# A change to a kernel

A Trainium2 kernel in raw Bass. Each change is traced through the code before it is run; then its result is given, and at the end why.

## The inputs

From the reference program:

~~~python
kernel_name = 'mk_seq_postln_d1_jaxref_r8_cdbf9e'
_drawn_inputs = setup_inputs
def setup_inputs(seed: int=0):
    np.random.seed(seed)
    _w = jnp.asarray
    def _L0_attn_setup():
        import jax, jax.numpy as jnp
        import numpy as np
        N_HEADS = 16
        HEAD_DIM = 64
        DIM = 128
        BATCH = 2
        SEQ = 256
        key = jax.random.key(seed)
        ks = jax.random.split(key, 6)
        hd = N_HEADS * HEAD_DIM
        scale_in = 1.0 / np.sqrt(DIM)
        scale_out = 1.0 / np.sqrt(hd)
        return {'x': jax.random.normal(ks[0], (BATCH, SEQ, DIM), dtype=jnp.float32), 'Wq': jax.random.normal(ks[1], (DIM, hd), dtype=jnp.float32) * scale_in, 'Wk': jax.random.normal(ks[2], (DIM, hd), dtype=jnp.float32) * scale_in, 'Wv': jax.random.normal(ks[3], (DIM, hd), dtype=jnp.float32) * scale_in, 'Wo': jax.random.normal(ks[4], (hd, DIM), dtype=jnp.float32) * scale_out, 'bo': jnp.zeros((DIM,), dtype=jnp.float32)}
    _L0_attn_in = _L0_attn_setup()
    def _L0_ffn_setup():
        import jax, jax.numpy as jnp
        import numpy as np
        TOP_K = 2
        key = jax.random.key(seed)
        k1, k2, k3, k4 = jax.random.split(key, 4)
        B, S, H, F, E = (2, 256, 128, 352, 8)
        hidden_states = jax.random.normal(k1, (B, S, H), dtype=jnp.float32)
        wqkv = jax.random.normal(k2, (3 * E, H), dtype=jnp.float32) * 0.02
        w1 = jax.random.normal(k3, (E, 2 * F, H), dtype=jnp.float32) * 0.02
        w2 = jax.random.normal(k4, (E, H, F), dtype=jnp.float32) * 0.02
        return {'hidden_states': hidden_states, 'wqkv': wqkv, 'w1': w1, 'w2': w2}
    _L0_ffn_in = _L0_ffn_setup()
    _d = {'L0_attn_x': _L0_attn_in['x'], 'L0_attn_Wq': _L0_attn_in['Wq'], 'L0_attn_Wk': _L0_attn_in['Wk'], 'L0_attn_Wv': _L0_attn_in['Wv'], 'L0_attn_Wo': _L0_attn_in['Wo'], 'L0_attn_bo': _L0_attn_in['bo'], 'L0_ffn_wqkv': _L0_ffn_in['wqkv'], 'L0_ffn_w1': _L0_ffn_in['w1'], 'L0_ffn_w2': _L0_ffn_in['w2']}
    _x0 = _d['L0_attn_x']
    _d['L0_attn_x'] = jax.random.normal(jax.random.fold_in(jax.random.key(seed), 1), (2, 1024, 128), dtype=_x0.dtype)
    del _x0
    return _d
def setup_inputs(seed=0):
    import zlib
    import numpy as np
    out = dict(_drawn_inputs(seed))
    spreads = {'L0_attn_bo': (0.0, 0.1)}
    factors = {'L0_ffn_wqkv': 8.0, 'L0_ffn_w1': 8.0, 'L0_ffn_w2': 8.0}
    for name, (base, spread) in spreads.items():
        noise = np.random.default_rng([zlib.crc32(name.encode()), seed]).standard_normal(out[name].shape)
        drawn = base * np.exp(spread * noise) if base else spread * noise
        out[name] = jnp.asarray(drawn.astype(out[name].dtype))
    for name, factor in factors.items():
        out[name] = (out[name] * factor).astype(out[name].dtype)
    return out
~~~

## The kernel

This version passes the check below. Parts that the changes do not touch are left out, as marked.

~~~python
from contextlib import ExitStack
import concourse.bass as bass
from concourse import mybir
ALU = mybir.AluOpType
ACT = mybir.ActivationFunctionType
AX = mybir.AxisListType
F32 = mybir.dt.float32
F32R = mybir.dt.float32r
F16 = mybir.dt.float16
P = 128
B, S, D = 2, 1024, 128
H, HD = 16, 64
E, F = 8, 352
T = B * S // P
TB = S // P
PAIRS = B * H // 2
VW = 2 * HD + 1
EPS = 1e-5
SCALE = HD ** -0.5
EXP_BIAS = 4.0
V_TOP = 32768.0
POOL_COLS = 832
CH = 8
PCH = 2 * CH
LEAD_S = 3
LEAD_M = 14
PRO_MISC = 9
MISC = 10
F_CHUNKS = [(0, 128), (128, 128), (256, 96)]
def load_and_values(nc, io, mem):
    with ExitStack() as ctx:
        sb = lambda name, shape, dt: ctx.enter_context(nc.sbuf_tensor(name, shape, dt))
        sem = lambda name: ctx.enter_context(nc.semaphore(name))
# ... lines 34 to 40 left out
        vps = ctx.enter_context(nc.psum_tensor("vps", [P, 2, 2, 512], F32))
# ... lines 42 to 47 left out
        block = ctx.enter_context(nc.Block())
        @block.sync
        def _(sp):
            sp.dma_start(xT[:], io["xT"]).then_inc(s_xT, 16)
            sp.dma_start(wv[:], io["Wv"]).then_inc(s_wv, 16)
            sp.dma_start(mem["y"][:], io["x"].rearrange("b (t p) d -> p (b t) d", p=P)).then_inc(s_x, 16)
            sp.dma_start(bo[:], io["bo"].rearrange("(a d) -> a d", a=1).broadcast_to([P, D])).then_inc(s_bo, 16)
            for t in range(T):
                sp.wait_ge(s_vhi, 2 * t + 2)
                sp.wait_ge(s_vlo, 2 * t + 2)
                b, i = divmod(t, TB)
                dst = io["v_dram"][b * H // 2:(b + 1) * H // 2, :, i, :].rearrange("j p c -> p j c")
                sp.dma_start(dst, vt[:, t % 2].rearrange("p (j a) c -> p j (a c)", a=2)).then_inc(s_vout[t % 2], 16)
            for k in range(2):
                sp.wait_ge(s_vout[k], 16 * T // 2)
        @block.gpsimd
        def _(pool):
            nc.gpsimd.memset(mem["ident"][:], 0.0).then_inc(s_zero, 1)
            pool.wait_ge(s_zero, 1)
            nc.gpsimd.affine_select(out=mem["ident"][:], in_=mem["ident"][:], compare_op=ALU.not_equal, fill=1.0,
                                    base=0, pattern=[[-1, P]], channel_multiplier=1).then_inc(s_ident, 1)
            pool.wait_ge(s_top, 2)
            nc.gpsimd.partition_all_reduce(alltops[:], tops[:], P, bass.bass_isa.ReduceOp.max).then_inc(s_alltop, 1)
            pool.wait_ge(s_ident, 1)
# ... lines 72 to 99 left out
        def _(act):
            act.wait_ge(s_bound, 3)
            act.wait_ge(s_ones, 1)
            for t in range(T):
                if t >= 2:
                    act.wait_ge(s_vout[t % 2], 16 * (t // 2))
                for h in range(2):
                    act.wait_ge(s_vps, 2 * t + h + 1)
                    part = vt[:, t % 2, h * H // 2:(h + 1) * H // 2, :]
                    nc.scalar.activation(part[:, :, 0:HD], vps[:, t % 2, h, :].rearrange("p (h c) -> p h c", c=HD),
                                         ACT.Copy, scale=mem["vscale"][:, 0:1]).then_inc(s_vhi, 1)
        @block.tensor
        def _(pe):
            pe.wait_ge(s_xT, 16)
            pe.wait_ge(s_wv, 16)
            for t in range(T):
                for h in range(2):
                    if t >= 2:
                        pe.wait_ge(s_vlo, 2 * (t - 2) + h + 1)
                    nc.tensor.matmul(vps[:, t % 2, h, :], xT[:, t * P:(t + 1) * P], wv[:, h * 512:(h + 1) * 512],
                                     start=True, stop=True).then_inc(s_vps, 1)
def attention(nc, io, mem):
    with ExitStack() as ctx:
        sb = lambda name, shape, dt: ctx.enter_context(nc.sbuf_tensor(name, shape, dt))
        sem = lambda name: ctx.enter_context(nc.semaphore(name))
# ... lines 125 to 140 left out
        sps = ctx.enter_context(nc.psum_tensor("sps", [P, 2, 1024], F32))
        mps = ctx.enter_context(nc.psum_tensor("mps", [P, 1024], F32))
        ops = ctx.enter_context(nc.psum_tensor("ops", [P, 512], F32))
        misc = ctx.enter_context(nc.psum_tensor("misc", [P, 512], F32))
        O = ops[:, 0:4 * (HD + 1)].rearrange("p (q c) -> p q c", c=HD + 1)
# ... lines 146 to 148 left out
        s_exp, s_hi = sem("s_exp"), sem("s_hi")
        s_mx, s_subv, s_used, s_oevac = sem("s_mx"), sem("s_subv"), sem("s_used"), sem("s_oevac")
        s_rec, s_init, s_subp = sem("s_rec"), sem("s_init"), sem("s_subp")
        block = ctx.enter_context(nc.Block())
# ... lines 153 to 217 left out
        def _(pe):
# ... lines 219 to 250 left out
            def turn_maxima(a, job, items):
                pe.wait_ge(s_mx, items)
                pe.wait_ge(s_used, job)
                nc.tensor.transpose(misc[0:TB, 0:P], mx[:, a, :], mem["ident"][:]).then_inc(s_misc, 1)
            def turn_output(par, half, job, units):
                pe.wait_ge(s_oevac, units)
                pe.wait_ge(s_used, job)
                for q in range(4):
                    mm = nc.tensor.transpose(misc[:, q * P:(q + 1) * P], mem["ao"][:, par, 4 * half + q, :],
                                             mem["ident"][:])
                mm.then_inc(s_misc, 1)
            def project_output(par, job, loads):
                pe.wait_ge(s_wo, loads)
                pe.wait_ge(s_used, job)
                for q in range(4):
                    mm = nc.tensor.matmul(misc[:, q * P:(q + 1) * P], aoT[:, q, :], mem["wo"][:, par, :],
                                          start=True, stop=True)
                mm.then_inc(s_misc, 1)
            def values(par, a, c, n, pair):
                half, kk = divmod(c, CH // 2)
# ... lines 271 to 277 left out
                for kt in range(2):
                    v = vbuf[:, par, 2 * kk + kt, a, :]
                    for q in range(4):
# ... lines 281 to 285 left out
                        mm = nc.tensor.matmul(O[:, q, :], pl[:, buf, w], v[:, 0:HD + 1], start=False,
                                              stop=(kk == CH // 2 - 1 and kt == 1 and q == 3), skip_group_check=True)
                mm.then_inc(s_pv, 1)
            for pair in range(2):
                for k in range(4):
# ... lines 291 to 332 left out
        @block.scalar
        def _(act):
            def exps(c, n):
                act.wait_ge(s_scores, n + 1)
                buf = q = n if c is None else c
                nc.scalar.activation(p32[:, q % 4, :], sps[:, buf % 2, :], ACT.Exp, bias=EXP_BIAS, scale=SCALE)
                nc.scalar.activation(ph[:, q % 4, :], sps[:, buf % 2, :], ACT.Exp, bias=EXP_BIAS, scale=SCALE).then_inc(s_exp, 1)
            def send_max(par, a, jobs, sent):
                act.wait_ge(s_used, jobs)
                if sent is not None:
                    act.wait_ge(s_negm, sent)
                act.dma_start(q_lm[HD:HD + 1, par, a, :].bitcast(F32),
                              negm[:, a, :].bitcast(F32)).then_inc(s_negm, 16)
            def round_piece(k, job, spread):
                if spread is not None and k == 0:
                    for a in range(2):
                        act.wait_ge(s_head[a], spread)
                act.wait_ge(s_misc, job + 1)
                nc.scalar.copy(hi[:, k // 2, k % 2 * 512:(k % 2 + 1) * 512], misc[:]).then_inc(s_hi, 1)
            for pair in range(2):
                for k in range(4):
# ... lines 354 to 358 left out
            with act.Fori(0, PAIRS // 2) as it:
                for par in range(2):
                    pp = it * 2 + par
                    for s in range(PCH):
# ... lines 363 to 368 left out
                        if s == 10:
                            send_max(1 - par, 0, PRO_MISC + MISC * pp + MISC, 32 * pp + 32)
            act.wait_ge(s_negm, 16 * (2 * PAIRS + 1))
        @block.gpsimd
        def _(pool):
            def low_parts(c, n):
                pool.wait_ge(s_exp, n + 1)
                nc.gpsimd.tensor_tensor(pl[:, c % 4, 0:POOL_COLS], p32[:, c % 4, 0:POOL_COLS],
                                        ph[:, c % 4, 0:POOL_COLS], ALU.subtract).then_inc(s_subp, 1)
            low_parts(0, 0)
            low_parts(1, 1)
            low_parts(2, 2)
            with pool.Fori(0, PAIRS * PCH // 4) as it:
                for s in range(4):
                    low_parts(s + LEAD_S, it * 4 + s + LEAD_S)
        @block.vector
        def _(dve):
            def reduce_max(slot, qt, item):
                dve.wait_ge(s_maxmm, item + 1)
                nc.vector.tensor_reduce(mx[:, slot, qt:qt + 1], mps[:], AX.X, ALU.max).then_inc(s_mx, 1)
            def low_parts(c, n):
                dve.wait_ge(s_exp, n + 1)
                nc.vector.tensor_tensor(pl[:, c % 4, POOL_COLS:], p32[:, c % 4, POOL_COLS:],
                                        ph[:, c % 4, POOL_COLS:], ALU.subtract).then_inc(s_subv, 1)
            def rest_of_piece(k, job, pieces):
                dve.wait_ge(s_hi, pieces)
                cols = slice(k % 2 * 512, (k % 2 + 1) * 512)
                nc.vector.tensor_tensor(lo[:, k // 2, cols], misc[:], hi[:, k // 2, cols],
                                        ALU.subtract).then_inc(s_used, 1)
            def negate_maxima(a, job, sent):
                if sent is not None:
                    dve.wait_ge(s_negm, sent)
                dve.wait_ge(s_misc, job + 1)
                nc.vector.tensor_scalar(negm[:, a, :], misc[0:TB, 0:P], -1.0, None, ALU.mult).then_inc(s_used, 1)
            def take_turned(job):
                dve.wait_ge(s_misc, job + 1)
                nc.vector.tensor_scalar(aoT[:].rearrange("p q t -> p (q t)"), misc[:], mem["vinv"][:, 0:1], None,
                                        ALU.mult).then_inc(s_used, 1)
            def add_output(batch, half, job):
                dve.wait_ge(s_misc, job + 1)
                y = mem["y"][:, bass.ds(batch * TB + 4 * half, 4), :]
                nc.vector.tensor_tensor(y, misc[:].rearrange("p (q d) -> p q d", q=4), y, ALU.add).then_inc(s_used, 1)
            def normalise(par, a, half, unit):
                dve.wait_ge(s_pv, 4 * unit + 4)
                nc.vector.reciprocal(rec[:], O[:, :, HD]).then_inc(s_rec, 1)
                dve.wait_ge(s_rec, unit + 1)
                nc.vector.tensor_tensor(mem["ao"][:, par, 4 * half:4 * half + 4, a * HD:(a + 1) * HD], O[:, :, 0:HD],
                                        rec[:].unsqueeze(2).broadcast_to([P, 4, HD]),
                                        ALU.mult).then_inc(s_oevac, 1)
            nc.vector.memset(k_h1[HD:HD + 1].bitcast(F32), 1.0).then_inc(s_init, 1)
            nc.vector.memset(mem["ao"][:, 1], 0.0).then_inc(s_oevac, 1)
# ... lines 420 to 455 left out
def norm_and_gates(nc, io, mem):
    with ExitStack() as ctx:
        sb = lambda name, shape, dt: ctx.enter_context(nc.sbuf_tensor(name, shape, dt))
        sem = lambda name: ctx.enter_context(nc.semaphore(name))
        sq = sb("sq", [P, T, D], F32)
        st = sb("st", [P, 6, T], F32)
        wg = sb("wg", [P, 3 * E], F32)
        mixed = sb("mixed", [P, T, 3 * E], F32)
        prod = sb("prod", [P, T, E, E], F32)
        pv = sb("pv", [P, T, E, E], F32)
        g = sb("g", [P, 12, T, E], F32)
        one = sb("one", [P, 8, T], F32)
        rank = sb("rank", [P, E], F32)
        tps = ctx.enter_context(nc.psum_tensor("tps", [P, 2, 512], F32))
        gps = ctx.enter_context(nc.psum_tensor("gps", [P, 512], F32))
        s_wg, s_chain, s_sq, s_root = sem("s_wg"), sem("s_chain"), sem("s_sq"), sem("s_root")
        s_x1, s_turn, s_copied, s_mixed = sem("s_x1"), sem("s_turn"), sem("s_copied"), sem("s_mixed")
        s_shift, s_exp = sem("s_shift"), sem("s_exp")
        block = ctx.enter_context(nc.Block())
        @block.sync
        def _(sp):
            sp.dma_start(wg[:], io["wqkvT"]).then_inc(s_wg, 16)
            sp.wait_ge(s_wg, 16)
        @block.tensor
        def _(pe):
            pe.wait_ge(s_x1, 1)
            for t in range(T):
                if t >= 8 and t % 4 == 0:
                    pe.wait_ge(s_copied, t // 4 - 1)
                tr = nc.tensor.transpose(tps[:, t // 4 % 2, t % 4 * P:(t % 4 + 1) * P], mem["y"][:, t, :],
                                         mem["ident"][:])
                if t % 4 == 3:
                    tr.then_inc(s_turn, 1)
            pe.wait_ge(s_wg, 16)
            for t in range(T):
                if t % 4 == 0:
                    pe.wait_ge(s_copied, t // 4 + 1)
                mm = nc.tensor.matmul(gps[:, t * 3 * E:(t + 1) * 3 * E], mem["x1T"][:, t * P:(t + 1) * P], wg[:],
                                      start=True, stop=True)
            mm.then_inc(s_mixed, 1)
        @block.scalar
        def _(act):
            layer_norm_act(nc, act, mem["y"], sq, st, s_chain, s_sq, s_root)
            for k in range(T // 4):
                act.wait_ge(s_turn, k + 1)
                nc.scalar.copy(mem["x1T"][:, k * 512:(k + 1) * 512], tps[:, k % 2, :]).then_inc(s_copied, 1)
            act.wait_ge(s_shift, 1)
            nc.scalar.activation(prod[:], prod[:], ACT.Exp).then_inc(s_exp, 1)
            act.wait_ge(s_shift, 2)
            nc.scalar.activation(one[:, 2, :], one[:, 1, :], ACT.Exp).then_inc(s_exp, 1)
        @block.vector
        def _(dve):
            steps = [0]
            def then(ins):
                steps[0] += 1
                ins.then_inc(s_chain, 1)
                dve.wait_ge(s_chain, steps[0])
            layer_norm_dve(nc, dve, then, mem["y"], mem["y"], sq, st, s_sq, s_root, s_x1)
            for e in range(E):
                last = nc.vector.memset(rank[:, e:e + 1], float(E - e))
            then(last)
            dve.wait_ge(s_mixed, 1)
            then(nc.vector.tensor_copy(mixed[:].rearrange("p t c -> p (t c)"), gps[:, 0:T * 3 * E]))
            q, k, v = (mixed[:, :, i * E:(i + 1) * E] for i in range(3))
            full = [P, T, E, E]
            rows = lambda x: x.unsqueeze(3).broadcast_to(full)
            cols = lambda x: x.unsqueeze(2).broadcast_to(full)
            then(nc.vector.tensor_tensor(prod[:], rows(q), cols(k), ALU.mult))
            then(nc.vector.tensor_reduce(g[:, 0], prod[:], AX.X, ALU.max))
            nc.vector.tensor_tensor(prod[:], prod[:], rows(g[:, 0]), ALU.subtract).then_inc(s_shift, 1)
            dve.wait_ge(s_exp, 1)
            then(nc.vector.tensor_reduce(g[:, 1], prod[:], AX.X, ALU.add))
            then(nc.vector.tensor_tensor(pv[:], prod[:], cols(v), ALU.mult))
            then(nc.vector.tensor_reduce(g[:, 2], pv[:], AX.X, ALU.add))
            then(nc.vector.reciprocal(g[:, 3], g[:, 1]))
            then(nc.vector.tensor_tensor(g[:, 4], g[:, 2], g[:, 3], ALU.mult))
            each = lambda x: x.unsqueeze(2).broadcast_to([P, T, E])
            ranks = rank[:].unsqueeze(1).broadcast_to([P, T, E])
            def largest(logits, top, first, hot, scratch):
                then(nc.vector.tensor_reduce(top, logits, AX.X, ALU.max))
                then(nc.vector.tensor_tensor(scratch, logits, each(top), ALU.is_equal))
                then(nc.vector.tensor_tensor(scratch, scratch, ranks, ALU.mult))
                then(nc.vector.tensor_reduce(first, scratch, AX.X, ALU.max))
                then(nc.vector.tensor_tensor(hot, ranks, each(first), ALU.is_equal))
            largest(g[:, 4], one[:, 4, :], one[:, 5, :], g[:, 5], g[:, 6])
            then(nc.vector.scalar_tensor_tensor(out=g[:, 7], in0=g[:, 5], scalar=-3e38, in1=g[:, 4],
                                                op0=ALU.mult, op1=ALU.add))
            largest(g[:, 7], one[:, 6, :], one[:, 7, :], g[:, 8], g[:, 6])
            nc.vector.tensor_tensor(one[:, 1, :], one[:, 6, :], one[:, 4, :], ALU.subtract).then_inc(s_shift, 1)
            dve.wait_ge(s_exp, 2)
            then(nc.vector.tensor_scalar(one[:, 3, :], one[:, 2, :], 1.0, None, ALU.add))
            then(nc.vector.reciprocal(one[:, 0, :], one[:, 3, :]))
            then(nc.vector.tensor_tensor(one[:, 5, :], one[:, 2, :], one[:, 0, :], ALU.mult))
            then(nc.vector.tensor_tensor(g[:, 9], g[:, 5], each(one[:, 0, :]), ALU.mult))
            then(nc.vector.tensor_tensor(g[:, 10], g[:, 8], each(one[:, 5, :]), ALU.mult))
            then(nc.vector.tensor_tensor(mem["gate"][:], g[:, 9], g[:, 10], ALU.add))
def layer_norm_act(nc, act, src, sq, st, s_chain, s_sq, s_root):
    act.wait_ge(s_chain, 3)
    nc.scalar.activation(sq[:], src[:], ACT.Square).then_inc(s_sq, 1)
    act.wait_ge(s_chain, 5)
    nc.scalar.activation(st[:, 4, :], st[:, 3, :], ACT.Sqrt).then_inc(s_root, 1)
def layer_norm_dve(nc, dve, then, src, dst, sq, st, s_sq, s_root, s_done):
    full = [P, T, D]
    each = lambda x: x.unsqueeze(2).broadcast_to(full)
    then(nc.vector.tensor_reduce(st[:, 0, :], src[:], AX.X, ALU.add))
    then(nc.vector.tensor_scalar(st[:, 1, :], st[:, 0, :], 1.0 / D, None, ALU.mult))
    then(nc.vector.tensor_tensor(src[:], src[:], each(st[:, 1, :]), ALU.subtract))
    dve.wait_ge(s_sq, 1)
    then(nc.vector.tensor_reduce(st[:, 2, :], sq[:], AX.X, ALU.add))
    then(nc.vector.tensor_scalar(st[:, 3, :], st[:, 2, :], 1.0 / D, EPS, ALU.mult, ALU.add))
    dve.wait_ge(s_root, 1)
    then(nc.vector.reciprocal(st[:, 5, :], st[:, 4, :]))
    nc.vector.tensor_tensor(dst[:], src[:], each(st[:, 5, :]), ALU.mult).then_inc(s_done, 1)
def experts(nc, io, mem):
    BL = T // 4
    NC = len(F_CHUNKS)
    UNITS = BL * 2
    with ExitStack() as ctx:
        sb = lambda name, shape, dt: ctx.enter_context(nc.sbuf_tensor(name, shape, dt))
        sem = lambda name: ctx.enter_context(nc.semaphore(name))
        w1 = sb("w1", [P, 2, 2 * F], F32)
        w1_hi = sb("w1_hi", [P, 2, 2 * F], F32R)
        w1_lo = sb("w1_lo", [P, 2, 2 * F], F32R)
        x_hi = sb("x_hi", [P, T * P], F32R)
        x_lo = sb("x_lo", [P, T * P], F32R)
# ... lines 581 to 583 left out
        part = sb("part", [P, 4, D], F32)
        aps = ctx.enter_context(nc.psum_tensor("aps", [P, 3, 512], F32))
        gps = ctx.enter_context(nc.psum_tensor("gps2", [P, 3, 512], F32))
        yps = ctx.enter_context(nc.psum_tensor("yps", [P, 2, 512], F32))
        s_w = [sem("s_we0"), sem("s_we1")]
        s_xhi, s_xlo, s_whi, s_wlo = sem("s_xhi"), sem("s_xlo"), sem("s_whi"), sem("s_wlo")
        s_h, s_silu, s_he, s_y, s_part, s_add = (sem(n) for n in ("s_h", "s_silu", "s_he", "s_y", "s_part", "s_add"))
        block = ctx.enter_context(nc.Block())
        @block.sync
        def _(sp):
            def ready(x):
                return sp.snap(sp.to_reg(x))
            def load(e, par):
                sp.dma_start(w1[:, par, :], io["w1T"][bass.ds(e, 1), :, :].rearrange("o h f -> h (o f)"))\
                    .then_inc(s_w[par], 16)
                sp.dma_start(w2[:, par, 0:2, :], io["w2T"][bass.ds(e, 1), 0:2 * P, :].rearrange(
                    "o (c p) h -> p (o c) h", p=P)).then_inc(s_w[par], 16)
                sp.dma_start(w2[0:F - 2 * P, par, 2, :], io["w2T"][bass.ds(e, 1), 2 * P:F, :].rearrange(
                    "o p h -> (o p) h")).then_inc(s_w[par], 16)
            load(0, 0)
            load(1, 1)
            with sp.Fori(0, E // 2) as it:
                for par in range(2):
                    expert = ready((it * 2 + par + 2) % E)
                    used = ready(it * UNITS + (par + 1) * BL)
                    loaded = ready(it * 48 + 48)
                    sp.wait_ge(s_y, used)
                    sp.wait_ge(s_w[par], loaded)
                    load(expert, par)
            for par in range(2):
                sp.wait_ge(s_w[par], 48 * (E // 2 + 1))
        @block.tensor
        def _(pe):
            def hidden(it, k):
                over, t = divmod(k, UNITS * NC)
                u, c = divmod(t, NC)
                par, bl = divmod(u, BL)
                if bl == 0 and c == 0:
                    pe.wait_ge(s_wlo, (it + over) * 2 + par + 1)
                    pe.wait_ge(s_w[par], (it + over) * 48 + 48)
                off, n = F_CHUNKS[c]
                x = slice(bl * 512, (bl + 1) * 512)
                for out, o in ((aps, off), (gps, F + off)):
                    w = slice(o, o + n)
                    nc.tensor.matmul(out[0:n, t % 3, :], w1_hi[:, par, w], x_hi[:, x], start=True, stop=False)
                    nc.tensor.matmul(out[0:n, t % 3, :], w1_hi[:, par, w], x_lo[:, x], start=False, stop=False)
                    mm = nc.tensor.matmul(out[0:n, t % 3, :], w1_lo[:, par, w], x_hi[:, x], start=False, stop=True)
                mm.then_inc(s_h, 1)
            def down(it, k):
                u, c = divmod(k, NC)
# ... lines 634 to 639 left out
                if c == NC - 1:
                    mm.then_inc(s_y, 1)
            pe.wait_ge(s_xlo, BL)
            hidden(0, 0)
            hidden(0, 1)
            with pe.Fori(0, E // 2) as it:
# ... lines 646 to 649 left out
        def _(act):
            def round_w1(par, n):
                act.wait_ge(s_w[par], n)
                nc.scalar.copy(w1_hi[:, par, :], w1[:, par, :]).then_inc(s_whi, 1)
            for bl in range(BL):
                cols = slice(bl * 512, (bl + 1) * 512)
                nc.scalar.copy(x_hi[:, cols], mem["x1T"][:, cols]).then_inc(s_xhi, 1)
                if bl == 0:
                    round_w1(0, 48)
            def silus(it, k):
                t = k % (UNITS * NC)
                n = F_CHUNKS[t % NC][1]
                act.wait_ge(s_h, it * (UNITS * NC) + k + 1)
                nc.scalar.activation(silu[0:n, t % 3, :], aps[0:n, t % 3, :], ACT.Silu).then_inc(s_silu, 1)
            silus(0, 0)
            silus(0, 1)
            with act.Fori(0, E // 2) as it:
                for k in range(UNITS * NC):
                    silus(it, k + 2)
                    if k == BL // 2 * NC:
                        round_w1(1, it * 48 + 48)
                    if k == (BL + BL // 2) * NC:
                        round_w1(0, it * 48 + 96)
        @block.gpsimd
        def _(pool):
            def rest_of_w1(par, n):
                pool.wait_ge(s_whi, n)
                nc.gpsimd.tensor_tensor(w1_lo[:, par, :], w1[:, par, :], w1_hi[:, par, :],
                                        ALU.subtract).then_inc(s_wlo, 1)
            rest_of_w1(0, 1)
            with pool.Fori(0, E // 2) as it:
                rest_of_w1(1, it * 2 + 2)
                rest_of_w1(0, it * 2 + 3)
        @block.vector
        def _(dve):
            def gated(it, k):
                t = k % (UNITS * NC)
                n = F_CHUNKS[t % NC][1]
                dve.wait_ge(s_silu, it * (UNITS * NC) + k + 1)
                nc.vector.tensor_tensor(he[0:n, t % 3, :], silu[0:n, t % 3, :], gps[0:n, t % 3, :],
                                        ALU.mult).then_inc(s_he, 1)
            def add_unit(it, u):
                par, bl = divmod(u, BL)
                unit = it * UNITS + u
                dve.wait_ge(s_y, unit + 1)
                gate = mem["gate"][:, bl * 4:(bl + 1) * 4, bass.ds(it * 2 + par, 1)].broadcast_to([P, 4, D])
                nc.vector.tensor_tensor(part[:], yps[:, u % 2, :].rearrange("p (q d) -> p q d", q=4), gate,
                                        ALU.mult).then_inc(s_part, 1)
                dve.wait_ge(s_part, unit + 1)
                y = mem["acc"][:, bl * 4:(bl + 1) * 4, :]
                nc.vector.tensor_tensor(y, y, part[:], ALU.add).then_inc(s_add, 1)
            for bl in range(BL):
                cols = slice(bl * 512, (bl + 1) * 512)
                dve.wait_ge(s_xhi, bl + 1)
                nc.vector.tensor_tensor(x_lo[:, cols], mem["x1T"][:, cols], x_hi[:, cols],
                                        ALU.subtract).then_inc(s_xlo, 1)
            gated(0, 0)
            gated(0, 1)
            with dve.Fori(0, E // 2) as it:
# ... lines 709 to 712 left out
def finish(nc, io, mem):
    with ExitStack() as ctx:
        sb = lambda name, shape, dt: ctx.enter_context(nc.sbuf_tensor(name, shape, dt))
        sem = lambda name: ctx.enter_context(nc.semaphore(name))
        sq = sb("sq2", [P, T, D], F32)
        st = sb("st2", [P, 6, T], F32)
        s_chain, s_sq, s_root, s_done, s_out = (sem(n) for n in ("s_chain2", "s_sq2", "s_root2", "s_done", "s_out"))
        block = ctx.enter_context(nc.Block())
        @block.scalar
        def _(act):
            layer_norm_act(nc, act, mem["acc"], sq, st, s_chain, s_sq, s_root)
        @block.vector
        def _(dve):
            steps = [0]
            def then(ins):
                steps[0] += 1
                ins.then_inc(s_chain, 1)
                dve.wait_ge(s_chain, steps[0])
            layer_norm_dve(nc, dve, then, mem["acc"], mem["acc"], sq, st, s_sq, s_root, s_done)
        @block.sync
        def _(sp):
            sp.wait_ge(s_done, 1)
            sp.dma_start(io["out"].rearrange("b (t p) d -> p (b t) d", p=P), mem["acc"][:]).then_inc(s_out, 16)
            sp.wait_ge(s_out, 16)
def bass_transformer_layer_moe(nc, x, xT, Wq, Wk, Wv, Wo, bo, wqkvT, w1T, w2T, out):
    io = dict(x=x, xT=xT, Wq=Wq, Wk=Wk, Wv=Wv, Wo=Wo, bo=bo, wqkvT=wqkvT, w1T=w1T, w2T=w2T, out=out)
    io["v_dram"] = nc.dram_tensor("v_dram", [PAIRS, P, TB, 2 * VW], F16, kind="Internal").ap()
    with ExitStack() as ctx:
        sb = lambda name, shape, dt: ctx.enter_context(nc.sbuf_tensor(name, shape, dt))
        mem = {
            "ident": sb("ident", [P, P], F32),
            "y": sb("y", [P, T, D], F32),
            "ao": sb("ao", [P, 2, TB, P], F32),
            "wo": sb("wo", [P, 2, D], F32),
            "vinv": sb("vinv", [P, 1], F32),
            "vscale": sb("vscale", [P, 1], F32),
        }
        load_and_values(nc, io, mem)
        attention(nc, io, mem)
        mem["x1T"] = sb("x1T", [P, T * P], F32)
        mem["gate"] = sb("gate", [P, T, E], F32)
        norm_and_gates(nc, io, mem)
        mem["acc"] = mem["y"]
        experts(nc, io, mem)
        finish(nc, io, mem)
def kernel(L0_attn_x, L0_attn_Wq, L0_attn_Wk, L0_attn_Wv, L0_attn_Wo, L0_attn_bo, L0_ffn_wqkv, L0_ffn_w1, L0_ffn_w2):
# ... lines 759 to 762 left out
    ins = {
        "x": x,
        "xT": np.ascontiguousarray(x.reshape(B * S, D).T),
        "Wq": L0_attn_Wq, "Wk": L0_attn_Wk, "Wv": L0_attn_Wv, "Wo": L0_attn_Wo, "bo": L0_attn_bo,
        "wqkvT": np.ascontiguousarray(np.asarray(L0_ffn_wqkv).T),
        "w1T": np.ascontiguousarray(np.asarray(L0_ffn_w1).transpose(0, 2, 1)),
# ... lines 769 to 772 left out
    for name, a in ins.items():
        a = np.ascontiguousarray(a)
        arrays[f"in_{name}"] = a
        args.append(nc.dram_tensor(f"in_{name}", a.shape, mybir.dt.from_np(a.dtype), kind="ExternalInput").ap())
    args.append(nc.dram_tensor("out_0", (B, S, D), F32, kind="ExternalOutput").ap())
# ... lines 778 to 781 left out
~~~

## The check

Each version is built for the chip and then run in the instruction-level simulator with its race detector on. The run must end, and the outputs must be finite and agree with the reference within bounds. A version can fail by a data race, a semaphore race, a deadlock, NaN or inf, wrong values, a read of memory that it has not written, or a refusal by the build. The simulator fills memory that was never written with NaN and refuses most reads of bytes that still belong to an earlier tile.

## Change 1, to the kernel above

~~~diff
--- before.py
+++ after.py
@@ -453,140 +453,77 @@
             for half in range(2):
                 take_turned(job + 2 * half)
                 add_output(B - 1, half, job + 2 * half + 1)
-def norm_and_gates(nc, io, mem):
-    with ExitStack() as ctx:
-        sb = lambda name, shape, dt: ctx.enter_context(nc.sbuf_tensor(name, shape, dt))
-        sem = lambda name: ctx.enter_context(nc.semaphore(name))
-        sq = sb("sq", [P, T, D], F32)
-        st = sb("st", [P, 6, T], F32)
-        wg = sb("wg", [P, 3 * E], F32)
-        mixed = sb("mixed", [P, T, 3 * E], F32)
-        prod = sb("prod", [P, T, E, E], F32)
-        pv = sb("pv", [P, T, E, E], F32)
-        g = sb("g", [P, 12, T, E], F32)
-        one = sb("one", [P, 8, T], F32)
-        rank = sb("rank", [P, E], F32)
-        tps = ctx.enter_context(nc.psum_tensor("tps", [P, 2, 512], F32))
-        gps = ctx.enter_context(nc.psum_tensor("gps", [P, 512], F32))
-        s_wg, s_chain, s_sq, s_root = sem("s_wg"), sem("s_chain"), sem("s_sq"), sem("s_root")
-        s_x1, s_turn, s_copied, s_mixed = sem("s_x1"), sem("s_turn"), sem("s_copied"), sem("s_mixed")
-        s_shift, s_exp = sem("s_shift"), sem("s_exp")
-        block = ctx.enter_context(nc.Block())
-        @block.sync
-        def _(sp):
-            sp.dma_start(wg[:], io["wqkvT"]).then_inc(s_wg, 16)
-            sp.wait_ge(s_wg, 16)
-        @block.tensor
-        def _(pe):
-            pe.wait_ge(s_x1, 1)
-            for t in range(T):
-                if t >= 8 and t % 4 == 0:
-                    pe.wait_ge(s_copied, t // 4 - 1)
-                tr = nc.tensor.transpose(tps[:, t // 4 % 2, t % 4 * P:(t % 4 + 1) * P], mem["y"][:, t, :],
-                                         mem["ident"][:])
-                if t % 4 == 3:
-                    tr.then_inc(s_turn, 1)
-            pe.wait_ge(s_wg, 16)
-            for t in range(T):
-                if t % 4 == 0:
-                    pe.wait_ge(s_copied, t // 4 + 1)
-                mm = nc.tensor.matmul(gps[:, t * 3 * E:(t + 1) * 3 * E], mem["x1T"][:, t * P:(t + 1) * P], wg[:],
-                                      start=True, stop=True)
-            mm.then_inc(s_mixed, 1)
-        @block.scalar
-        def _(act):
-            layer_norm_act(nc, act, mem["y"], sq, st, s_chain, s_sq, s_root)
-            for k in range(T // 4):
-                act.wait_ge(s_turn, k + 1)
-                nc.scalar.copy(mem["x1T"][:, k * 512:(k + 1) * 512], tps[:, k % 2, :]).then_inc(s_copied, 1)
-            act.wait_ge(s_shift, 1)
-            nc.scalar.activation(prod[:], prod[:], ACT.Exp).then_inc(s_exp, 1)
-            act.wait_ge(s_shift, 2)
-            nc.scalar.activation(one[:, 2, :], one[:, 1, :], ACT.Exp).then_inc(s_exp, 1)
-        @block.vector
-        def _(dve):
-            steps = [0]
-            def then(ins):
-                steps[0] += 1
-                ins.then_inc(s_chain, 1)
-                dve.wait_ge(s_chain, steps[0])
-            layer_norm_dve(nc, dve, then, mem["y"], mem["y"], sq, st, s_sq, s_root, s_x1)
-            for e in range(E):
-                last = nc.vector.memset(rank[:, e:e + 1], float(E - e))
-            then(last)
-            dve.wait_ge(s_mixed, 1)
-            then(nc.vector.tensor_copy(mixed[:].rearrange("p t c -> p (t c)"), gps[:, 0:T * 3 * E]))
-            q, k, v = (mixed[:, :, i * E:(i + 1) * E] for i in range(3))
-            full = [P, T, E, E]
-            rows = lambda x: x.unsqueeze(3).broadcast_to(full)
-            cols = lambda x: x.unsqueeze(2).broadcast_to(full)
-            then(nc.vector.tensor_tensor(prod[:], rows(q), cols(k), ALU.mult))
-            then(nc.vector.tensor_reduce(g[:, 0], prod[:], AX.X, ALU.max))
-            nc.vector.tensor_tensor(prod[:], prod[:], rows(g[:, 0]), ALU.subtract).then_inc(s_shift, 1)
-            dve.wait_ge(s_exp, 1)
-            then(nc.vector.tensor_reduce(g[:, 1], prod[:], AX.X, ALU.add))
-            then(nc.vector.tensor_tensor(pv[:], prod[:], cols(v), ALU.mult))
-            then(nc.vector.tensor_reduce(g[:, 2], pv[:], AX.X, ALU.add))
-            then(nc.vector.reciprocal(g[:, 3], g[:, 1]))
-            then(nc.vector.tensor_tensor(g[:, 4], g[:, 2], g[:, 3], ALU.mult))
-            each = lambda x: x.unsqueeze(2).broadcast_to([P, T, E])
-            ranks = rank[:].unsqueeze(1).broadcast_to([P, T, E])
-            def largest(logits, top, first, hot, scratch):
-                then(nc.vector.tensor_reduce(top, logits, AX.X, ALU.max))
-                then(nc.vector.tensor_tensor(scratch, logits, each(top), ALU.is_equal))
-                then(nc.vector.tensor_tensor(scratch, scratch, ranks, ALU.mult))
-                then(nc.vector.tensor_reduce(first, scratch, AX.X, ALU.max))
-                then(nc.vector.tensor_tensor(hot, ranks, each(first), ALU.is_equal))
-            largest(g[:, 4], one[:, 4, :], one[:, 5, :], g[:, 5], g[:, 6])
-            then(nc.vector.scalar_tensor_tensor(out=g[:, 7], in0=g[:, 5], scalar=-3e38, in1=g[:, 4],
-                                                op0=ALU.mult, op1=ALU.add))
-            largest(g[:, 7], one[:, 6, :], one[:, 7, :], g[:, 8], g[:, 6])
-            nc.vector.tensor_tensor(one[:, 1, :], one[:, 6, :], one[:, 4, :], ALU.subtract).then_inc(s_shift, 1)
-            dve.wait_ge(s_exp, 2)
-            then(nc.vector.tensor_scalar(one[:, 3, :], one[:, 2, :], 1.0, None, ALU.add))
-            then(nc.vector.reciprocal(one[:, 0, :], one[:, 3, :]))
-            then(nc.vector.tensor_tensor(one[:, 5, :], one[:, 2, :], one[:, 0, :], ALU.mult))
-            then(nc.vector.tensor_tensor(g[:, 9], g[:, 5], each(one[:, 0, :]), ALU.mult))
-            then(nc.vector.tensor_tensor(g[:, 10], g[:, 8], each(one[:, 5, :]), ALU.mult))
-            then(nc.vector.tensor_tensor(mem["gate"][:], g[:, 9], g[:, 10], ALU.add))
-def layer_norm_act(nc, act, src, sq, st, s_chain, s_sq, s_root):
-    act.wait_ge(s_chain, 3)
-    nc.scalar.activation(sq[:], src[:], ACT.Square).then_inc(s_sq, 1)
-    act.wait_ge(s_chain, 5)
-    nc.scalar.activation(st[:, 4, :], st[:, 3, :], ACT.Sqrt).then_inc(s_root, 1)
-def layer_norm_dve(nc, dve, then, src, dst, sq, st, s_sq, s_root, s_done):
-    full = [P, T, D]
-    each = lambda x: x.unsqueeze(2).broadcast_to(full)
-    then(nc.vector.tensor_reduce(st[:, 0, :], src[:], AX.X, ALU.add))
-    then(nc.vector.tensor_scalar(st[:, 1, :], st[:, 0, :], 1.0 / D, None, ALU.mult))
-    then(nc.vector.tensor_tensor(src[:], src[:], each(st[:, 1, :]), ALU.subtract))
-    dve.wait_ge(s_sq, 1)
-    then(nc.vector.tensor_reduce(st[:, 2, :], sq[:], AX.X, ALU.add))
-    then(nc.vector.tensor_scalar(st[:, 3, :], st[:, 2, :], 1.0 / D, EPS, ALU.mult, ALU.add))
-    dve.wait_ge(s_root, 1)
-    then(nc.vector.reciprocal(st[:, 5, :], st[:, 4, :]))
-    nc.vector.tensor_tensor(dst[:], src[:], each(st[:, 5, :]), ALU.mult).then_inc(s_done, 1)
-def experts(nc, io, mem):
+def layer_norm(nc, src, stats, mv, rstd, sems, offset, then):
+    s_var, s_root, s_rstd, s_normed = sems
+    def statistics(dve, g):
+        tiles = range(4 * g, 4 * g + 4)
+        for t in tiles:
+            ins = nc.vector.bn_stats(stats[:, t, :], src[:, t, :])
+        then(ins)
+        for t in tiles:
+            ins = nc.vector.bn_aggr(mv[:, t, :], stats[:, t, :])
+        then(ins)
+        nc.vector.tensor_scalar(mv[:, 4 * g:4 * g + 4, 1:2], mv[:, 4 * g:4 * g + 4, 1:2], EPS, None,
+                                ALU.add).then_inc(s_var, 1)
+    def reciprocal(dve, g):
+        dve.wait_ge(s_root, offset + g + 1)
+        nc.vector.reciprocal(rstd[:, 4 * g:4 * g + 4], rstd[:, 4 * g:4 * g + 4]).then_inc(s_rstd, 1)
+    def vector(dve):
+        statistics(dve, 0)
+        for g in range(1, T // 4):
+            statistics(dve, g)
+            reciprocal(dve, g - 1)
+        reciprocal(dve, T // 4 - 1)
+    def root(act, g):
+        act.wait_ge(s_var, offset + g + 1)
+        nc.scalar.activation(rstd[:, 4 * g:4 * g + 4], mv[:, 4 * g:4 * g + 4, 1], ACT.Sqrt).then_inc(s_root, 1)
+    def apply(pool):
+        for g in range(T // 4):
+            pool.wait_ge(s_rstd, offset + g + 1)
+            for t in range(4 * g, 4 * g + 4):
+                nc.gpsimd.tensor_scalar(src[:, t, :], src[:, t, :], mv[:, t, 0:1], rstd[:, t:t + 1],
+                                        ALU.subtract, ALU.mult).then_inc(s_normed, 1)
+    return vector, root, apply
+def mixture(nc, io, mem):
     BL = T // 4
     NC = len(F_CHUNKS)
     UNITS = BL * 2
     with ExitStack() as ctx:
         sb = lambda name, shape, dt: ctx.enter_context(nc.sbuf_tensor(name, shape, dt))
         sem = lambda name: ctx.enter_context(nc.semaphore(name))
+        y = mem["y"]
+        stats = sb("stats", [P, T, 6], F32)
+        mv = sb("mv", [P, T, 2], F32)
+        rstd = sb("rstd", [P, T], F32)
+        wg = sb("wg", [P, 3 * E], F32)
+        mixed = sb("mixed", [P, T, 3 * E], F32)
+        prod = sb("prod", [P, T, E, E], F32)
+        pv = sb("pv", [P, T, E, E], F32)
+        g = sb("g", [P, 9, T, E], F32)
+        one = sb("one", [P, 5, T], F32)
+        rank = sb("rank", [P, E], F32)
+        gate = sb("gate", [P, T, E], F32)
+        x1T = sb("x1T", [P, T * P], F32)
+        x_hi = sb("x_hi", [P, T * P], F32R)
+        x_lo = sb("x_lo", [P, T * P], F32R)
         w1 = sb("w1", [P, 2, 2 * F], F32)
         w1_hi = sb("w1_hi", [P, 2, 2 * F], F32R)
         w1_lo = sb("w1_lo", [P, 2, 2 * F], F32R)
-        x_hi = sb("x_hi", [P, T * P], F32R)
-        x_lo = sb("x_lo", [P, T * P], F32R)
         w2 = sb("w2", [P, 2, NC, D], F32)
         silu = sb("silu", [P, 3, 512], F32)
         he = sb("he", [P, 3, 512], F32)
         part = sb("part", [P, 4, D], F32)
         aps = ctx.enter_context(nc.psum_tensor("aps", [P, 3, 512], F32))
-        gps = ctx.enter_context(nc.psum_tensor("gps2", [P, 3, 512], F32))
+        gps = ctx.enter_context(nc.psum_tensor("gps", [P, 3, 512], F32))
         yps = ctx.enter_context(nc.psum_tensor("yps", [P, 2, 512], F32))
+        tps = yps
+        mps = gps[:, 2, 0:T * 3 * E]
         s_w = [sem("s_we0"), sem("s_we1")]
-        s_xhi, s_xlo, s_whi, s_wlo = sem("s_xhi"), sem("s_xlo"), sem("s_whi"), sem("s_wlo")
+        s_wg, s_chain = sem("s_wg"), sem("s_chain")
+        norm_sems = s_var, s_root, s_rstd, s_normed = [sem(n) for n in ("s_var", "s_root", "s_rstd", "s_normed")]
+        s_turn, s_copied, s_mixmm, s_mixed = sem("s_turn"), sem("s_copied"), sem("s_mixmm"), sem("s_mixed")
+        s_shift, s_gexp, s_out = sem("s_shift"), sem("s_gexp"), sem("s_out")
+        s_xlo, s_whi, s_wlo = sem("s_xlo"), sem("s_whi"), sem("s_wlo")
         s_h, s_silu, s_he, s_y, s_part, s_add = (sem(n) for n in ("s_h", "s_silu", "s_he", "s_y", "s_part", "s_add"))
         block = ctx.enter_context(nc.Block())
         @block.sync
@@ -600,6 +537,7 @@
                     "o (c p) h -> p (o c) h", p=P)).then_inc(s_w[par], 16)
                 sp.dma_start(w2[0:F - 2 * P, par, 2, :], io["w2T"][bass.ds(e, 1), 2 * P:F, :].rearrange(
                     "o p h -> (o p) h")).then_inc(s_w[par], 16)
+            sp.dma_start(wg[:], io["wqkvT"]).then_inc(s_wg, 16)
             load(0, 0)
             load(1, 1)
             with sp.Fori(0, E // 2) as it:
@@ -612,8 +550,28 @@
                     load(expert, par)
             for par in range(2):
                 sp.wait_ge(s_w[par], 48 * (E // 2 + 1))
+            out = io["out"].rearrange("b (t p) d -> p (b t) d", p=P)
+            for k in range(T // 4):
+                sp.wait_ge(s_normed, T + 4 * k + 4)
+                sp.dma_start(out[:, 4 * k:4 * k + 4, :], y[:, 4 * k:4 * k + 4, :]).then_inc(s_out, 16)
+            sp.wait_ge(s_out, 16 * (T // 4))
         @block.tensor
         def _(pe):
+            for t in range(T):
+                k = t // 4
+                if k >= 2 and t % 4 == 0:
+                    pe.wait_ge(s_xlo, k - 1)
+                pe.wait_ge(s_normed, t + 1)
+                tr = nc.tensor.transpose(tps[:, k % 2, t % 4 * P:(t % 4 + 1) * P], y[:, t, :], mem["ident"][:])
+                if t % 4 == 3:
+                    tr.then_inc(s_turn, 1)
+            pe.wait_ge(s_wg, 16)
+            for t in range(T):
+                if t % 4 == 0:
+                    pe.wait_ge(s_copied, t // 4 + 1)
+                mm = nc.tensor.matmul(mps[:, t * 3 * E:(t + 1) * 3 * E], x1T[:, t * P:(t + 1) * P], wg[:],
+                                      start=True, stop=True)
+            mm.then_inc(s_mixmm, 1)
             def hidden(it, k):
                 over, t = divmod(k, UNITS * NC)
                 u, c = divmod(t, NC)
@@ -642,6 +600,7 @@
             pe.wait_ge(s_xlo, BL)
             hidden(0, 0)
             hidden(0, 1)
+            pe.wait_ge(s_mixed, 1)
             with pe.Fori(0, E // 2) as it:
                 for k in range(UNITS * NC):
                     hidden(it, k + 2)
@@ -651,11 +610,21 @@
             def round_w1(par, n):
                 act.wait_ge(s_w[par], n)
                 nc.scalar.copy(w1_hi[:, par, :], w1[:, par, :]).then_inc(s_whi, 1)
-            for bl in range(BL):
-                cols = slice(bl * 512, (bl + 1) * 512)
-                nc.scalar.copy(x_hi[:, cols], mem["x1T"][:, cols]).then_inc(s_xhi, 1)
-                if bl == 0:
-                    round_w1(0, 48)
+            def take_turned(k):
+                cols = slice(k * 512, (k + 1) * 512)
+                act.wait_ge(s_turn, k + 1)
+                nc.scalar.copy(x_hi[:, cols], tps[:, k % 2, :])
+                nc.scalar.copy(x1T[:, cols], tps[:, k % 2, :]).then_inc(s_copied, 1)
+            _, root, _ = layer_norm(nc, y, stats, mv, rstd, norm_sems, 0, None)
+            for k in range(T // 4):
+                root(act, k)
+                if k >= 2:
+                    take_turned(k - 2)
+            take_turned(T // 4 - 2)
+            take_turned(T // 4 - 1)
+            round_w1(0, 48)
+            act.wait_ge(s_mixmm, 1)
+            nc.scalar.copy(mixed[:].rearrange("p t c -> p (t c)"), mps).then_inc(s_mixed, 1)
             def silus(it, k):
                 t = k % (UNITS * NC)
                 n = F_CHUNKS[t % NC][1]
@@ -663,6 +632,10 @@
                 nc.scalar.activation(silu[0:n, t % 3, :], aps[0:n, t % 3, :], ACT.Silu).then_inc(s_silu, 1)
             silus(0, 0)
             silus(0, 1)
+            act.wait_ge(s_shift, 1)
+            nc.scalar.activation(prod[:], prod[:], ACT.Exp).then_inc(s_gexp, 1)
+            act.wait_ge(s_shift, 2)
+            nc.scalar.activation(g[:, 4], g[:, 4], ACT.Exp).then_inc(s_gexp, 1)
             with act.Fori(0, E // 2) as it:
                 for k in range(UNITS * NC):
                     silus(it, k + 2)
@@ -670,18 +643,28 @@
                         round_w1(1, it * 48 + 48)
                     if k == (BL + BL // 2) * NC:
                         round_w1(0, it * 48 + 96)
+            _, root, _ = layer_norm(nc, y, stats, mv, rstd, norm_sems, T // 4, None)
+            for k in range(T // 4):
+                root(act, k)
         @block.gpsimd
         def _(pool):
             def rest_of_w1(par, n):
                 pool.wait_ge(s_whi, n)
                 nc.gpsimd.tensor_tensor(w1_lo[:, par, :], w1[:, par, :], w1_hi[:, par, :],
                                         ALU.subtract).then_inc(s_wlo, 1)
+            layer_norm(nc, y, stats, mv, rstd, norm_sems, 0, None)[2](pool)
             rest_of_w1(0, 1)
             with pool.Fori(0, E // 2) as it:
                 rest_of_w1(1, it * 2 + 2)
                 rest_of_w1(0, it * 2 + 3)
+            layer_norm(nc, y, stats, mv, rstd, norm_sems, T // 4, None)[2](pool)
         @block.vector
         def _(dve):
+            steps = [0]
+            def then(ins):
+                steps[0] += 1
+                ins.then_inc(s_chain, 1)
+                dve.wait_ge(s_chain, steps[0])
             def gated(it, k):
                 t = k % (UNITS * NC)
                 n = F_CHUNKS[t % NC][1]
@@ -692,48 +675,64 @@
                 par, bl = divmod(u, BL)
                 unit = it * UNITS + u
                 dve.wait_ge(s_y, unit + 1)
-                gate = mem["gate"][:, bl * 4:(bl + 1) * 4, bass.ds(it * 2 + par, 1)].broadcast_to([P, 4, D])
-                nc.vector.tensor_tensor(part[:], yps[:, u % 2, :].rearrange("p (q d) -> p q d", q=4), gate,
+                weight = gate[:, bl * 4:(bl + 1) * 4, bass.ds(it * 2 + par, 1)].broadcast_to([P, 4, D])
+                nc.vector.tensor_tensor(part[:], yps[:, u % 2, :].rearrange("p (q d) -> p q d", q=4), weight,
                                         ALU.mult).then_inc(s_part, 1)
                 dve.wait_ge(s_part, unit + 1)
-                y = mem["acc"][:, bl * 4:(bl + 1) * 4, :]
-                nc.vector.tensor_tensor(y, y, part[:], ALU.add).then_inc(s_add, 1)
+                rows = y[:, bl * 4:(bl + 1) * 4, :]
+                nc.vector.tensor_tensor(rows, rows, part[:], ALU.add).then_inc(s_add, 1)
+            layer_norm(nc, y, stats, mv, rstd, norm_sems, 0, then)[0](dve)
             for bl in range(BL):
                 cols = slice(bl * 512, (bl + 1) * 512)
-                dve.wait_ge(s_xhi, bl + 1)
-                nc.vector.tensor_tensor(x_lo[:, cols], mem["x1T"][:, cols], x_hi[:, cols],
+                dve.wait_ge(s_copied, bl + 1)
+                nc.vector.tensor_tensor(x_lo[:, cols], tps[:, bl % 2, :], x_hi[:, cols],
                                         ALU.subtract).then_inc(s_xlo, 1)
+            for e in range(E):
+                last = nc.vector.memset(rank[:, e:e + 1], float(E - e))
+            then(last)
+            q, k, v = (mixed[:, :, i * E:(i + 1) * E] for i in range(3))
+            full = [P, T, E, E]
+            rows = lambda x: x.unsqueeze(3).broadcast_to(full)
+            cols = lambda x: x.unsqueeze(2).broadcast_to(full)
+            dve.wait_ge(s_mixed, 1)
+            then(nc.vector.tensor_tensor(prod[:], rows(q), cols(k), ALU.mult))
+            then(nc.vector.tensor_reduce(g[:, 0], prod[:], AX.X, ALU.max))
+            nc.vector.tensor_tensor(prod[:], prod[:], rows(g[:, 0]), ALU.subtract).then_inc(s_shift, 1)
             gated(0, 0)
+            dve.wait_ge(s_gexp, 1)
+            nc.vector.tensor_tensor(pv[:], prod[:], cols(v), ALU.mult)
+            then(nc.vector.tensor_reduce(g[:, 1], prod[:], AX.X, ALU.add))
+            nc.vector.tensor_reduce(g[:, 2], pv[:], AX.X, ALU.add)
+            then(nc.vector.reciprocal(g[:, 3], g[:, 1]))
+            then(nc.vector.tensor_tensor(g[:, 3], g[:, 2], g[:, 3], ALU.mult))
+            each = lambda x: x.unsqueeze(2).broadcast_to([P, T, E])
+            ranks = rank[:].unsqueeze(1).broadcast_to([P, T, E])
+            then(nc.vector.tensor_reduce(one[:, 0, :], g[:, 3], AX.X, ALU.max))
+            nc.vector.tensor_tensor(g[:, 4], g[:, 3], each(one[:, 0, :]), ALU.subtract).then_inc(s_shift, 1)
+            def largest(logits, top, first, hot, scratch):
+                then(nc.vector.tensor_tensor(scratch, logits, each(top), ALU.is_equal))
+                then(nc.vector.tensor_tensor(scratch, scratch, ranks, ALU.mult))
+                then(nc.vector.tensor_reduce(first, scratch, AX.X, ALU.max))
+                then(nc.vector.tensor_tensor(hot, ranks, each(first), ALU.is_equal))
+            largest(g[:, 3], one[:, 0, :], one[:, 1, :], g[:, 5], g[:, 6])
+            then(nc.vector.scalar_tensor_tensor(out=g[:, 7], in0=g[:, 5], scalar=-3e38, in1=g[:, 3],
+                                                op0=ALU.mult, op1=ALU.add))
             gated(0, 1)
+            then(nc.vector.tensor_reduce(one[:, 2, :], g[:, 7], AX.X, ALU.max))
+            largest(g[:, 7], one[:, 2, :], one[:, 3, :], g[:, 8], g[:, 6])
+            then(nc.vector.tensor_tensor(g[:, 5], g[:, 5], g[:, 8], ALU.add))
+            dve.wait_ge(s_gexp, 2)
+            then(nc.vector.tensor_tensor(g[:, 6], g[:, 4], g[:, 5], ALU.mult))
+            then(nc.vector.tensor_reduce(one[:, 4, :], g[:, 6], AX.X, ALU.add))
+            then(nc.vector.reciprocal(one[:, 3, :], one[:, 4, :]))
+            then(nc.vector.tensor_tensor(gate[:], g[:, 6], each(one[:, 3, :]), ALU.mult))
             with dve.Fori(0, E // 2) as it:
                 for k in range(UNITS * NC):
                     gated(it, k + 2)
                     if k % NC == NC - 1:
                         add_unit(it, k // NC)
-def finish(nc, io, mem):
-    with ExitStack() as ctx:
-        sb = lambda name, shape, dt: ctx.enter_context(nc.sbuf_tensor(name, shape, dt))
-        sem = lambda name: ctx.enter_context(nc.semaphore(name))
-        sq = sb("sq2", [P, T, D], F32)
-        st = sb("st2", [P, 6, T], F32)
-        s_chain, s_sq, s_root, s_done, s_out = (sem(n) for n in ("s_chain2", "s_sq2", "s_root2", "s_done", "s_out"))
-        block = ctx.enter_context(nc.Block())
-        @block.scalar
-        def _(act):
-            layer_norm_act(nc, act, mem["acc"], sq, st, s_chain, s_sq, s_root)
-        @block.vector
-        def _(dve):
-            steps = [0]
-            def then(ins):
-                steps[0] += 1
-                ins.then_inc(s_chain, 1)
-                dve.wait_ge(s_chain, steps[0])
-            layer_norm_dve(nc, dve, then, mem["acc"], mem["acc"], sq, st, s_sq, s_root, s_done)
-        @block.sync
-        def _(sp):
-            sp.wait_ge(s_done, 1)
-            sp.dma_start(io["out"].rearrange("b (t p) d -> p (b t) d", p=P), mem["acc"][:]).then_inc(s_out, 16)
-            sp.wait_ge(s_out, 16)
+            dve.wait_ge(s_add, E * BL)
+            layer_norm(nc, y, stats, mv, rstd, norm_sems, T // 4, then)[0](dve)
 def bass_transformer_layer_moe(nc, x, xT, Wq, Wk, Wv, Wo, bo, wqkvT, w1T, w2T, out):
     io = dict(x=x, xT=xT, Wq=Wq, Wk=Wk, Wv=Wv, Wo=Wo, bo=bo, wqkvT=wqkvT, w1T=w1T, w2T=w2T, out=out)
     io["v_dram"] = nc.dram_tensor("v_dram", [PAIRS, P, TB, 2 * VW], F16, kind="Internal").ap()
@@ -749,12 +748,7 @@
         }
         load_and_values(nc, io, mem)
         attention(nc, io, mem)
-        mem["x1T"] = sb("x1T", [P, T * P], F32)
-        mem["gate"] = sb("gate", [P, T, E], F32)
-        norm_and_gates(nc, io, mem)
-        mem["acc"] = mem["y"]
-        experts(nc, io, mem)
-        finish(nc, io, mem)
+        mixture(nc, io, mem)
 def kernel(L0_attn_x, L0_attn_Wq, L0_attn_Wk, L0_attn_Wv, L0_attn_Wo, L0_attn_bo, L0_ffn_wqkv, L0_ffn_w1, L0_ffn_w2):
     import numpy as np
     import concourse.bacc as bacc
~~~

### Trace

1. Hunks in order.
 - `norm_and_gates`, both layer-norm helpers and the head of `experts` go. `layer_norm` arrives with `stats`, `mv`, `rstd` and s_var, s_root, s_rstd, s_normed.
 - `mixture` holds all buffers. PSUM is `aps` 3 banks, `gps` 3, `yps` 2; `tps` aliases `yps` and `mps` aliases bank 2 of `gps`.
 - sync: the `wg` load moves in, and output goes in four DMAs on s_out.
 - tensor: transposes and 16 gate matmuls come before `hidden`, and a wait on s_mixed precedes the loop.
 - scalar: `take_turned`, roots, the `mixed` copy, two Exps, then roots again after the loop.
 - gpsimd: `apply` before and after its loop.
 - vector: norm, `x_lo` from PSUM, gating between `gated` calls, a second norm.
 - `finish` goes; `mixture(nc, io, mem)` is called once.

2. Space. PSUM is 3+3+2 = 8 banks, exactly the bank count. SBUF in `mixture` is about 80 KB, far under the limit. `mps` is 16*24 = 384 columns, inside one bank.

3. Can the first norm deadlock? DVE order: stats 0, stats 1, recip 0 (s_root>=1), stats 2, recip 1 (2), stats 3, recip 2 (3), recip 3 (4). ACT order: root 0, 1, 2, `take_turned(0)`, root 3, `take_turned(1)`, then 2 and 3. `take_turned(0)` needs s_turn 1, hence s_normed 4, hence s_rstd 1, which recip 0 gives before any need of root 3. `take_turned(1)` needs s_rstd 2, given by recip 1. PE at t=8 waits s_xlo 1; DVE gives it after recip 3, once s_copied is 1. ACT is past root 3 by then. The cycle does not close on itself, so progress holds.

4. Are the norm's data ordered? The last `bn_stats` and the last `bn_aggr` of each group go through `then`, which waits s_chain. Earlier ones of the four rest on DVE being a strict FIFO, as the Trainium skill's PSUM page states for that queue. `mv[...,1:2]` is raised by EPS, then s_var; ACT waits `offset + g + 1` before reading it. `rstd` is written by ACT, inverted by DVE after s_root, read by Pool after s_rstd. Pool reads mean and rstd of group g while DVE writes other columns of `mv`. The arithmetic is (y-mean)*rstd with population variance. All Pool operands are SBUF, with [P,1] scalars of one dtype.

5. Do the `tps` banks collide? Group k uses bank k%2. PE writes bank 0 for k=0 and bank 1 for k=1. ACT reads bank k%2 after s_turn k+1, with `x_hi` first and `x1T` incrementing s_copied. DVE reads the same bank after s_copied bl+1, so ACT has left it. PE rewrites bank 0 at t=8 after s_xlo 1 and bank 1 at t=12 after s_xlo 2. While DVE reads bank 0, ACT may read bank 1, a different bank. `x_lo` has one PSUM input and one SBUF input, legal for VectorE. The removed s_xhi wait is covered by `dve.wait_ge(s_copied, bl + 1)`, since s_copied is incremented after the `x_hi` copy; PE's `pe.wait_ge(s_xlo, BL)` then implies all `x_hi` copies through s_copied.

6. Does `mps` clash with `hidden`? `hidden(0,0)` and `hidden(0,1)` write `gps` banks 0 and 1, while ACT copies bank 2. `hidden(0,2)` is the first to write bank 2, and stands after `pe.wait_ge(s_mixed, 1)`. Each gate matmul is a complete group with start and stop, on disjoint columns, so cleared bits on the bank cost nothing. `yps` is first written by `down` in the loop, after s_xlo 4 has emptied both `tps` banks. The lines of `down` are partly left out; the alias adds no need to them.

7. Is there a cycle between DVE, ACT and PE at the prologue? ACT: `round_w1(0,48)`, s_mixmm, copy to `mixed`, silu 0, silu 1, s_shift 1, Exp, s_shift 2, Exp. PE: gate matmuls after s_copied 4, then s_xlo 4, then hidden 0 with s_wlo 1. Pool gives s_wlo after its sixteen applies and s_whi 1. DVE: x_lo, rank, s_mixed, product, shift 1, `gated(0,0)`, s_gexp 1. Silu 0 and 1 need only PE, so shift 1 is reached, then Exp. DVE reaches shift 2 without needing ACT, and `gated(0,1)` needs silu 1, already issued. s_gexp 2 follows. No cycle.

8. Do the unchained DVE instructions read stale data? `pv` is written without an increment; the next, the `g[:,1]` reduce, is chained and waited, so in-order completion covers `pv` before the `g[:,2]` reduce. `g[:,2]` is followed by the waited reciprocal before its reader. `g[:,4]` is next touched by ACT after s_shift 2, and by DVE after s_gexp 2. Every step of `largest` is waited. Closed by those `then` calls.

9. Are the gates right? `g[:,4]` becomes exp(logit-top). `g[:,5]` holds the first hot column and `g[:,7]` masks it with -3e38. `g[:,8]` is the second, and the sum of the two masks is 0/1. `g[:,6]` = exp*mask, `one[:,4]` its sum, at least 1. The result is softmax over two, equal to the old 1/(1+e) and e/(1+e). Indices stay within 9 and 5. Scratch `g[:,6]` is overwritten only after its last use.

10. Names. `add_unit` makes `rows` local; the outer `rows` and `cols` lambdas are set after the slice loop ends. `q, k, v` unpack before `k` is reused by the final loop.

11. Weight ring. `w1` is still reloaded on s_y `it*8 + (par+1)*4`. s_whi totals 1 + 2*4 = 9, and Pool's last wait is 3*2+3 = 9. s_w reaches 240 = 3*48+96, matching the last round. Pool therefore leaves its loop and reaches the second apply.

12. Second norm. `dve.wait_ge(s_add, E * BL)` is 32, the 4 loops times 8 units. s_var, s_root and s_rstd run 5 to 8 with offset 4. s_normed goes from 16 to 32. Sync waits 20, 24, 28, 32 before each output slice, and 64 on s_out at the end. Pool rewrites y of group g only after s_rstd, so after its statistics. Old readers of `mv` and `rstd` on Pool finished before s_normed 16, which passes through PE, ACT and s_copied to DVE. DVE's adds into y come after the PE transposes by the same chain.

13. Weighing. No fault survives. The riskiest new access is `hidden(0,2)` on the bank shared with `mps`, closed by `pe.wait_ge(s_mixed, 1)`; next is the rewrite of `tps`, closed by `pe.wait_ge(s_xlo, k - 1)`. Residual doubt lies with the builder's acceptance of the bn instructions and of Pool's two-scalar form, on which the Trainium skill does not say more. The forecast is a pass.

Verdict before the run: it passes the check (chance of passing: 84 in 100).

### Result

The version passed the check.

## Why change 1 passed

A near version failed with a data race:

~~~text
PsumBankConflict: PSUM bank conflict (core 0): DVE READ(yps) and the earlier Activation READ(yps) both use PSUM bank 7, partitions 0-31, and nothing orders them: the earlier instruction is Activation instruction #663 and engine DVE is only synchronized with Activation instructions through #662.
Prior Instruction I-3561 : ACT TensorCopy out=[dt.float32@x1T_set+512:[[2048, 128], [1, 512]]] in=[dt.float32@yps_set+512:[[1024, 128], [1, 512]]]  update:S[s_copied]++1
[cut]
~~~

From that version to this one:

~~~diff
--- before.py
+++ after.py
@@ -524,5 +524,5 @@
         s_turn, s_copied, s_mixmm, s_mixed = sem("s_turn"), sem("s_copied"), sem("s_mixmm"), sem("s_mixed")
         s_shift, s_gexp, s_out = sem("s_shift"), sem("s_gexp"), sem("s_out")
-        s_xhi, s_xlo, s_whi, s_wlo = sem("s_xhi"), sem("s_xlo"), sem("s_whi"), sem("s_wlo")
+        s_xlo, s_whi, s_wlo = sem("s_xlo"), sem("s_whi"), sem("s_wlo")
         s_h, s_silu, s_he, s_y, s_part, s_add = (sem(n) for n in ("s_h", "s_silu", "s_he", "s_y", "s_part", "s_add"))
         block = ctx.enter_context(nc.Block())
@@ -561,5 +561,4 @@
                 k = t // 4
                 if k >= 2 and t % 4 == 0:
-                    pe.wait_ge(s_copied, k - 1)
                     pe.wait_ge(s_xlo, k - 1)
                 pe.wait_ge(s_normed, t + 1)
@@ -615,5 +614,5 @@
                 cols = slice(k * 512, (k + 1) * 512)
                 act.wait_ge(s_turn, k + 1)
-                nc.scalar.copy(x_hi[:, cols], tps[:, k % 2, :]).then_inc(s_xhi, 1)
+                nc.scalar.copy(x_hi[:, cols], tps[:, k % 2, :])
                 nc.scalar.copy(x1T[:, cols], tps[:, k % 2, :]).then_inc(s_copied, 1)
             _, root, _ = layer_norm(nc, y, stats, mv, rstd, norm_sems, 0, None)
@@ -686,5 +685,5 @@
             for bl in range(BL):
                 cols = slice(bl * 512, (bl + 1) * 512)
-                dve.wait_ge(s_xhi, bl + 1)
+                dve.wait_ge(s_copied, bl + 1)
                 nc.vector.tensor_tensor(x_lo[:, cols], tps[:, bl % 2, :], x_hi[:, cols],
                                         ALU.subtract).then_inc(s_xlo, 1)
~~~

The easiest place to break is the PSUM bank that the scalar and vector engines share. `take_turned` reads `tps[:, k % 2, :]` twice, into `x_hi` and then into `x1T`, and the vector engine reads the same bank for `x_lo`. This version increments `s_copied` only on the second copy, and the vector engine waits `dve.wait_ge(s_copied, bl + 1)`, so both reads are over.

The near version incremented `s_xhi` on the first copy and waited on that. The second copy could then still be reading. The message names it: instruction #663, `x1T_set+512` from `yps_set+512`, which is k = 1, in PSUM bank 7, with the vector engine synchronized only through #662, likely the `x_hi` copy.

The deciding rule is in the message and in the Trainium skill's PSUM page: two engines on one bank and quadrant collide, read against read included. On trn2 the collision raises an error and mostly returns wrong data to the readers.

Dropping `pe.wait_ge(s_copied, k - 1)` is safe, because `s_xlo` reaching k - 1 already implies that wait. The uncounted `x_hi` copy is covered by the scalar queue's strict FIFO order, which the skill states.

The trace in hindsight. The forecast was right. Step 5 decided it: "DVE reads the same bank after s_copied bl+1, so ACT has left it" is exactly what the near version lacked. Step 13 ranked `hidden(0,2)` as the riskiest access, though the near run failed at the pair of step 5.

Step 2 is false in "about 80 KB": the SBUF tensors allocated in `mixture` sum to 74,752 bytes per partition, which changes nothing. The other counts hold: `s_whi` 9, `s_w` 240, `s_add` 32, `s_normed` 32 and `s_out` 64. Step 7's "DVE reaches shift 2 without needing ACT" holds only from `s_gexp` 1 on: between the two shifts the vector engine waits on the scalar engine for `s_silu` 1, in `gated(0, 0)`, and for `s_gexp` 1; there is still no cycle.

The pass settles step 13's doubt whether the builder accepts `bn_stats`, `bn_aggr` and the Pool form with two scalars. Step 6 rested in part on `down`, whose lines are partly left out.

To carry over. When one engine reads a PSUM bank twice and another engine then reads it, check that the wait counts the last of those reads and not the one that produced the operand; two reads of one bank and quadrant by different engines conflict too, if nothing orders them.
